# A change to a kernel

A Trainium2 kernel in Tile. Each change is traced through the code before it is run; then its result is given, and at the end why.

## The inputs

From the reference program:

~~~python
kernel_name = 'mk_adj_preln_d2_adj_512_dbc679'
def setup_inputs(seed: int = 0):
    np.random.seed(seed)
    _w = jnp.asarray
    def _rec_inputs():
        import jax
        import jax.numpy as jnp
        _gk = jax.random.key(seed)
        x = -0.0002928 + 1 * jax.random.normal(jax.random.fold_in(_gk, 1), (4096, 512), jnp.float32)
        _a = jax.random.bernoulli(jax.random.fold_in(_gk, 2), 0.0078125, (4096, 4096))
        _a = jnp.logical_or(_a, jnp.swapaxes(_a, -1, -2))
        _a = jnp.logical_or(_a, jnp.eye(4096, dtype=bool))
        _af = _a.astype(jnp.float32)
        _af = _af * jax.random.uniform(jax.random.fold_in(_gk, 3), (4096, 4096), jnp.float32, 0.05, 5.41998)
        adj = _af
        return x, adj
    x, adj = _rec_inputs()
    def _L0_gnn_setup():
        import jax, jax.numpy as jnp
        import numpy as np
        N = 8192
        D = 512
        key = jax.random.key(seed)
        ks = jax.random.split(key, 6)
        s = 1.0 / np.sqrt(D)
        return {'x': jax.random.normal(ks[0], (N, D), jnp.float32), 'spatial_encoding': jax.random.normal(ks[1], (N, N), jnp.float32), 'edge_encoding': jax.random.normal(ks[2], (N, N), jnp.float32), 'Wq': jax.random.normal(ks[3], (D, D), jnp.float32) * s, 'bq': jnp.zeros((D,), jnp.float32), 'Wk': jax.random.normal(ks[4], (D, D), jnp.float32) * s, 'bk': jnp.zeros((D,), jnp.float32), 'Wv': jax.random.normal(ks[5], (D, D), jnp.float32) * s, 'bv': jnp.zeros((D,), jnp.float32)}
    _L0_gnn_all = _L0_gnn_setup()
    _L0_gnn_in = {k: v for k, v in _L0_gnn_all.items() if k in ('Wq', 'bq', 'Wk', 'bk', 'Wv', 'bv', )}
    del _L0_gnn_all
    def _L1_gnn_setup():
        import jax, jax.numpy as jnp
        import numpy as np
        N, IN_DIM, OUT_DIM, NHEAD = (4096, 512, 64, 8)
        LK_ALPHA = 0.2
        EPS = 1e-06
        NEG_FILL = -32768.0
        key = jax.random.key(seed)
        kx, kw, ka1, ka2, kg = jax.random.split(key, 5)
        x = jax.random.normal(kx, (N, IN_DIM), dtype=jnp.float32)
        lim_w = 1.414 * np.sqrt(6.0 / (IN_DIM + OUT_DIM * NHEAD))
        W = jax.random.uniform(kw, (IN_DIM, OUT_DIM * NHEAD), minval=-lim_w, maxval=lim_w, dtype=jnp.float32)
        lim_a = 1.414 * np.sqrt(6.0 / (OUT_DIM + NHEAD))
        a1 = jax.random.uniform(ka1, (OUT_DIM, NHEAD), minval=-lim_a, maxval=lim_a, dtype=jnp.float32)
        a2 = jax.random.uniform(ka2, (OUT_DIM, NHEAD), minval=-lim_a, maxval=lim_a, dtype=jnp.float32)
        adj = (jax.random.uniform(kg, (N, N)) < 0.05).astype(jnp.float32)
        adj = jnp.maximum(adj, jnp.eye(N, dtype=jnp.float32))
        graph = adj
        mask = adj.astype(bool)
        a_ln = jnp.ones((OUT_DIM,), dtype=jnp.float32)
        b_ln = jnp.zeros((OUT_DIM,), dtype=jnp.float32)
        return {'x': x, 'graph': graph, 'mask': mask, 'W': W, 'a1': a1, 'a2': a2, 'a_ln': a_ln, 'b_ln': b_ln}
    _L1_gnn_all = _L1_gnn_setup()
    _L1_gnn_in = {k: v for k, v in _L1_gnn_all.items() if k in ('W', 'a1', 'a2', 'a_ln', 'b_ln', )}
    del _L1_gnn_all
    return {
        "x": x,
        "adj": adj,
        "L0_gnn_Wq": _L0_gnn_in["Wq"],
        "L0_gnn_bq": _L0_gnn_in["bq"],
        "L0_gnn_Wk": _L0_gnn_in["Wk"],
        "L0_gnn_bk": _L0_gnn_in["bk"],
        "L0_gnn_Wv": _L0_gnn_in["Wv"],
        "L0_gnn_bv": _L0_gnn_in["bv"],
        "L1_gnn_W": _L1_gnn_in["W"],
        "L1_gnn_a1": _L1_gnn_in["a1"],
        "L1_gnn_a2": _L1_gnn_in["a2"],
        "L1_gnn_a_ln": _L1_gnn_in["a_ln"],
        "L1_gnn_b_ln": _L1_gnn_in["b_ln"],
    }
~~~

## The kernel

This version passes the check below. Parts that the changes do not touch are left out, as marked.

~~~python
import math
from contextlib import ExitStack
import concourse.bass as bass
import concourse.tile as tile
from concourse import mybir
from concourse.bass import ts
from concourse.masks import make_identity
from concourse._compat import with_exitstack
F32 = mybir.dt.float32
BF16 = mybir.dt.bfloat16
AF = mybir.ActivationFunctionType
ALU = mybir.AluOpType
# ... lines 13 to 15 left out
P = 128
N = 4096
D = 512
NH = 8
HD = 64
NB = N // P
SB = 4
NS = NB // SB
KC = D // P
# ... lines 25 to 30 left out
GC = 512
NI = N // GC
# ... lines 33 to 87 left out
):
# ... lines 89 to 114 left out
    q_d = dram.tile([NI, P, 7, KC // 2, GC // 2], F32, name="q_d")
    vt_d = dram.tile([NB // 2, P, 3, D // 2], F32, name="vt_d")
    x1_d = dram.tile([NI, 2, P, SB, 2, P], F32, name="x1_d")
# ... lines 118 to 122 left out
    own_d = dram.tile([NI, P, SB, 2, 2, P], F32, name="own_d")
# ... lines 124 to 128 left out
    def inverse_root(engine, pool, v, n, name):
# ... lines 130 to 134 left out
        seq(engine.tensor_scalar(w, w, -0.5, 1.5, ALU.mult, ALU.add))
# ... lines 136 to 162 left out
    def attention_vectors(prod):
        prod = prod.rearrange("p (h e) -> p h e", e=HD)
        for e in range(2):
            seq(nc.vector.tensor_scalar_mul(aa[e], aa[e], SLOPE))
            seq(nc.vector.tensor_mul(prod, aa[e], over_heads(bln2_sb)))
            seq(nc.vector.tensor_reduce(at_b[:, e, :], prod, AX.X, ALU.add))
            seq(nc.vector.tensor_mul(aa[e], aa[e], over_heads(aln_sb)))
        seq(nc.vector.tensor_scalar(bln2_sb, bln2_sb, 2.0, -1.0, ALU.mult, ALU.add))
    def group_constants():
# ... lines 172 to 182 left out
        for e in range(2):
# ... lines 184 to 186 left out
            seq(nc.vector.tensor_reduce(mine[:, e : e + 1], block, AX.X, ALU.add))
# ... lines 188 to 191 left out
            seq(nc.vector.scalar_tensor_tensor(
                back[:, e, 0:HD], bln2_sb, one, back[:, e, 0:HD], ALU.mult, ALU.add
            ))
    prep = ctx.enter_context(tc.tile_pool(name="prep", bufs=1))
    HW = D // 2 + NH
    w1_sb = prep.tile([P, KC, 2, HW], F32, name="w1_sb")
# ... lines 198 to 201 left out
    def center_weights():
        for g in range(2):
            w = w1_sb[:, :, g, 0 : D // 2].rearrange("p k (h e) -> p k h e", e=HD)
            m = prep.tile([P, KC, NH // 2], F32, name="w1m", tag="w1m", bufs=1)
            yield
            seq(nc.vector.tensor_reduce(m, w, AX.X, ALU.add))
# ... lines 208 to 211 left out
    def weigh_weights():
        for k in range(KC):
            for e in range(2):
                for g in range(2):
                    yield
                    t = prep.tile([P, NH // 2, HD], F32, name="prod", tag="prod", bufs=2)
# ... lines 218 to 222 left out
                    seq(nc.vector.tensor_reduce(
                        w1_sb[:, k, g, first : first + NH // 2], t, AX.X, ALU.add
                    ))
    def normalize_rows(ic, rows):
        mv = prep.tile([P, SB, 2], F32, name="lmv", tag="lmv", bufs=1)
        state = {}
        def stats(b):
            means(prep, [rows[:, k, :] for k in range(SB)], "l", mv, range(b, b + 2))
        def deviations():
            v = prep.tile([P, SB], F32, name="lv", tag="lv", bufs=1)
            seq(nc.gpsimd.tensor_scalar_add(v, mv[:, :, 1], LN_EPS))
            r = inverse_root(nc.gpsimd, prep, v, SB, "l")
            shift = prep.tile([P, SB], F32, name="shift", tag="shift", bufs=1)
# ... lines 236 to 255 left out
    with tc.tile_pool(name="rows_in", bufs=2) as rows_in, tc.tile_pool(
        name="early", bufs=2
    ) as early, tc.tile_pool(name="kv", bufs=1) as kv:
        aa.extend(kv.tile([P, NH, HD], F32, name=f"a{e}_sb") for e in (1, 2))
        v = kv.tile([P, NB, D], F32, name="v")
        TILES = [(ic, jt) for ic in range(NI) for jt in range(NB)]
        n_tiles = len(TILES)
        raws, queries_of = {}, {}
        def load_blocks(t, rows):
            for q in range(SB):
                seq(nc.sync.dma_start(
                    out=t[q * R : (q + 1) * R],
                    in_=rows[:, ts(q, P)].rearrange("(m r) c -> r m c", r=R),
                ))
        def turn_blocks(t, raw, c):
            seq(nc.vector.transpose(t.rearrange("p (m r) -> p m r", r=R), raw[:, :, ts(c, R)]))
        def load_adj0(s):
            ic, jt = TILES[s]
            ag = rows_in.tile([P, GC // R, P], F32, name="ag", tag="ag", bufs=2)
            load_blocks(ag, adj[ts(ic, GC), ts(jt // SB, GC)])
            for c in range(SB):
                raws[s + c] = ag
        FACTORS = ("B21", "B11", "T1", "T2", "B22", "T3", "T4")
        def load_chunk(ic, queue, factors=range(7)):
            loaded = queries_of.setdefault(ic, [])
            for f in factors:
                qt = early.tile([P, GC], F32, name="qt", tag="qt", bufs=11)
                seq(queue.dma_start(out=qt, in_=q_d[ic, :, f].rearrange("p k i -> p (k i)")))
                loaded.append(qt)
        H = GC // 2
        def side_b(ic, name):
            q = queries_of[ic][FACTORS.index(name)]
            return [q[:, ts(k, H)] for k in range(2)]
        def side_a(sb, pair, name):
            h, sums = hidden_of[sb]
            if name[0] == "A":
                f = ("A11", "A12", "A22").index(name)
                h = h.rearrange("p a b -> p (a b)").rearrange("p (f k t r) -> p f k t r", k=2, t=2, r=P)
                return [h[:, f, k, pair, :] for k in range(2)]
            return [sums[:, int(name[1]) - 1, k, pair, :] for k in range(2)]
        hidden_of = {}
        def hidden_tiles(sb):
            hidden_of[sb] = (
                kv.tile([P, KC, GC], F32, name="hT", tag="hT", bufs=2),
                kv.tile([P, 4, KC // 2, 2, P], F32, name="hS", tag="hS", bufs=2),
            )
            return hidden_of[sb]
        def load_hidden(sb):
            h, sums = hidden_tiles(sb)
            flat = "p a b c d -> p (a b c d)"
            seq(nc.sync.dma_start(
                out=h.rearrange("p a b -> p (a b)")[:, 0 : 3 * GC], in_=h_d[sb].rearrange(flat)
            ))
            seq(nc.sync.dma_start(out=sums.rearrange(flat), in_=s_d[sb].rearrange(flat)))
        with tc.tile_pool(name="proj_v", bufs=1) as pv, tc.tile_pool(
            name="proj_c", bufs=1
        ) as pc, tc.tile_pool(name="proj", bufs=2) as work, tc.tile_pool(name="proj_ps", bufs=2, space=PSUM) as psum:
# ... lines 313 to 318 stand in the diff
                    seq(nc.sync.dma_start(out=xt[:, b, :], in_=x[ts(sb * SB + b, P), :]))
                return xt
            def normalize(xt):
                mv = means(work, [xt[:, b, :] for b in range(SB)], "h")
                var = work.tile([P, SB], F32, name="hv", tag="hv", bufs=1)
                seq(nc.vector.tensor_scalar_add(var, mv[:, :, 1], LN_EPS))
                rstd = inverse_root(nc.vector, work, var, SB, "h")
                for b in range(SB):
                    seq(nc.vector.tensor_scalar(
                        xt[:, b, :], xt[:, b, :], mv[:, b, 0:1], rstd[:, b : b + 1],
                        ALU.subtract, ALU.mult,
                    ))
            mvs = {}
            def stats(sb, *blocks):
                if sb not in mvs:
                    mvs[sb] = work.tile([P, SB, 2], F32, name="hmv", tag="hmv", bufs=2)
                means(work, [xts[sb][:, b, :] for b in range(SB)], "h", mvs[sb], blocks)
            def normalize_ahead(sb):
                mv = mvs.pop(sb)
                var = work.tile([P, SB], F32, name="hv", tag="hv", bufs=1)
                seq(nc.gpsimd.tensor_scalar_add(var, mv[:, :, 1], LN_EPS))
                rstd = inverse_root(nc.gpsimd, work, var, SB, "h")
                shift = work.tile([P, SB], F32, name="hs", tag="hs", bufs=1)
                seq(nc.gpsimd.tensor_mul(shift, mv[:, :, 0], rstd))
                seq(nc.gpsimd.tensor_scalar_mul(shift, shift, -1.0))
                for b in range(SB):
                    seq(nc.scalar.activation(
                        xts[sb][:, b, :], xts[sb][:, b, :], AF.Identity,
                        scale=rstd[:, b : b + 1], bias=shift[:, b : b + 1],
                    ))
            def hidden(sb, xt):
                h, sums = hidden_tiles(sb)
                for k in range(KC):
                    pt = psum.tile([P, 512], F32, name="pt", tag="pt", bufs=4)
                    for b in range(SB):
                        seq(nc.tensor.transpose(pt[:, ts(b, P)], xt[:, b, ts(k, P)], ident))
                    seq(nc.scalar.activation(
                        rows_of_sources(h[:, k, :]),
                        pt.rearrange("p (q c r) -> p q c r", c=SB, r=R), AF.Relu,
                    ))
                a = h.rearrange("p k (t j r) -> p k t j r", j=2, r=P)
                a = {f"{j + 1}{k + 1}": a[:, 2 * k : 2 * k + 2, :, j, :]
                     for j in range(2) for k in range(2)}
                seq(nc.gpsimd.tensor_add(sums[:, 0], a["21"], a["22"]))
                seq(nc.gpsimd.tensor_sub(sums[:, 1], sums[:, 0], a["11"]))
                seq(nc.gpsimd.tensor_sub(sums[:, 2], a["11"], a["21"]))
                seq(nc.gpsimd.tensor_sub(sums[:, 3], a["12"], sums[:, 1]))
                for f, name in enumerate(("11", "12", "22")):
                    for k in range(2):
                        seq(nc.sync.dma_start(out=h_d[sb, :, f, k], in_=a[name][:, k]))
                flat = "p a b c d -> p (a b c d)"
                seq(nc.sync.dma_start(out=s_d[sb].rearrange(flat), in_=sums.rearrange(flat)))
# ... lines 371 to 393 left out
            def seven(sides, weights, operands, out_of, add_bias, between):
                seen = set()
                banks = {}
                for stage_ in STAGES:
                    for u in range(2):
                        for bank, a, b, start, to in stage_:
# ... lines 400 to 414 left out
                            else:
                                seen.add((to, u))
# ... lines 417 to 419 left out
            def values_of(sb, between):
                def add_bias(o, m, to, u):
                    seq(nc.vector.tensor_add(o, m, bv_sb[:, ts(int(to[1]) - 1, H)]))
                seven(
                    hidden_sides(sb), wv, lambda a, b, k, u: (a[:, k, u, :], b[:, k, :]),
                    lambda to, u: v[:, sb * SB + 2 * u + int(to[0]) - 1, ts(int(to[1]) - 1, H)],
                    add_bias, between,
                )
                for pair in range(SB // 2):
                    one, two = v[:, sb * SB + 2 * pair, :], v[:, sb * SB + 2 * pair + 1, :]
                    b11, b12, b21, b22 = one[:, 0:H], one[:, H:D], two[:, 0:H], two[:, H:D]
                    t = early.tile([P, 3, H], F32, name="tv", tag="tv", bufs=2)
                    seq(nc.gpsimd.tensor_sub(t[:, 0], b12, b11))
                    seq(nc.gpsimd.tensor_sub(t[:, 1], b22, b12))
                    seq(nc.gpsimd.tensor_sub(b12, b22, t[:, 0]))
                    seq(nc.gpsimd.tensor_sub(t[:, 2], b21, b12))
                    seq(nc.sync.dma_start(
                        out=vt_d[sb * (SB // 2) + pair].rearrange("p f d -> p (f d)"),
                        in_=t.rearrange("p f d -> p (f d)"),
                    ))
            half_scale = 0.5 / math.sqrt(D)
            def queries(sb, between):
                qs = pc.tile([P, KC, GC], F32, name="qs", tag="qs", bufs=1)
                def out_of(to, u):
                    o = 2 * (int(to[1]) - 1) + u
                    return qs[:, o, :].rearrange("p (q t j r) -> p j t q r", t=2, j=2, r=R)[:, int(to[0]) - 1]
                def add_bias(o, m, to, u):
                    n = 2 * (int(to[1]) - 1) + u
                    seq(nc.vector.tensor_scalar_add(
                        o, m.rearrange("p (t q r) -> p t q r", t=2, r=R), c_sb[:, n : n + 1]
                    ))
                seven(
                    hidden_sides(sb), wa, lambda a, b, k, u: (b[:, k, ts(u, P)], a[:, k]),
                    out_of, add_bias, between,
                )
                ts4 = prep.tile([P, SB, KC // 2, H], F32, name="ts4", tag="x1", bufs=1)
                t = [ts4[:, e] for e in range(4)]
                b = {f"{k + 1}{i + 1}": qs[:, 2 * k : 2 * k + 2, ts(i, H)]
                     for i in range(2) for k in range(2)}
                seq(nc.gpsimd.tensor_sub(t[0], b["12"], b["11"]))
                seq(nc.gpsimd.tensor_sub(t[1], b["22"], t[0]))
                seq(nc.gpsimd.tensor_sub(t[2], b["22"], b["12"]))
                seq(nc.gpsimd.tensor_sub(t[3], b["21"], t[1]))
                for f, name in enumerate(FACTORS):
                    seq(nc.sync.dma_start(
                        out=q_d[sb, :, f], in_=b[name[1:]] if name[0] == "B" else t[int(name[1]) - 1]
                    ))
            def room(first, blocks, m):
                return v[:, first : first + blocks, :].rearrange(
                    "p b d -> p (b d)"
                ).rearrange("p (m c) -> p m c", m=m)
            raw = {"q": room(16, KC, GC // R), "k": room(20, KC, GC // R)}
# ... lines 472 to 478 stand in the diff
            load_blocks(raw["q"], wqT)
            load_blocks(raw["k"], wkT)
            seq(nc.sync.dma_start(out=wk_rows, in_=wkT.rearrange("(k p) o -> p k o", p=P)))
            normalize(xts[0])
            wv = weight_sums(wv_sb, [
                pv.tile([P, 2, H], F32, name=f"wvt{e}") for e in range(3)
            ])
            hidden(0, xts.pop(0))
            xts[2] = load_x(2)
            seq(nc.scalar.dma_start(out=bv_sb, in_=bv[None, :].to_broadcast([P, D])))
            seq(nc.scalar.dma_start(out=bq_sb, in_=bq[None, :].to_broadcast([P, D])))
            load_vectors()
            def turn_weights(name, c):
                turn_blocks(turned[name][:, c, :], raw[name], c)
            def calls(f, *each):
                return [lambda a=a: f(*a) for a in each]
            values_of(0, calls(stats, (1, 0, 1), (1, 2, 3)) + [lambda: normalize_ahead(1)])
            for c in range(SB):
                turn_weights("q", c)
            hidden(1, xts.pop(1))
            xts[3] = load_x(3)
            seq(nc.gpsimd.tensor_mul(
                wk_rows, wk_rows, bq_sb.unsqueeze(1).to_broadcast([P, KC, D])
            ))
            values_of(1, calls(turn_weights, *(("k", c) for c in range(SB))))
            seq(nc.vector.tensor_reduce(c_sb, wk_rows, AX.X, ALU.add))
            seq(nc.vector.tensor_scalar_mul(c_sb, c_sb, half_scale))
            stats(2, *range(SB))
            normalize_ahead(2)
            attention_vectors(v[:, 15, :])
            for k in range(KC):
                pa_ps = psum.tile([P, 512], F32, name="pa", tag="XZ"[k % 2], bufs=2)
                for c in range(SB):
                    seq(nc.tensor.matmul(
                        pa_ps, turned["q"][:, c, ts(k, P)], turned["k"][:, c, :],
                        start=c == 0, stop=c == SB - 1,
                    ))
                seq(nc.scalar.activation(a_sb[:, k, :], pa_ps, AF.Identity, scale=half_scale))
            wa = weight_sums(a_sb, [
                early.tile([P, GC], F32, name="at", tag="qt", bufs=11).rearrange("p (k c) -> p k c", k=2)
                for _ in range(3)
            ])
            for k in range(KC):
                seq(nc.sync.dma_start(
                    out=w1_sb[:, k, :, 0 : D // 2], in_=two_halves(w1[ts(k, P), :])
                ))
            def aside():
                for work_of in (group_constants, center_weights, weigh_weights):
                    yield from work_of()
            rest = aside()
            def go_on():
                next(rest, None)
# ... lines 531 to 559 left out
        with tc.tile_pool(name="turns", bufs=6) as turns, tc.tile_pool(
            name="attn", bufs=2
        ) as work, tc.tile_pool(name="attn_ps", bufs=2, space=PSUM) as psum:
            later = {}
            turned, probs, sums, rows_of, totals = {}, {}, {}, {}, {}
            xz = psum.tile([P, 2, H], F32, name="XZ", tag="XZ", bufs=1)
            def load_sums(s):
                tv[s] = early.tile([P, 3, H], F32, name="tv", tag="tv", bufs=2)
# ... lines 568 to 571 left out
            tv, factors, rests = {}, {}, []
# ... lines 573 to 577 left out
            def for_layer_1(s):
# ... lines 579 to 583 left out
                seq(nc.vector.scalar_tensor_tensor(gs, ng, G_MASKED / NEG_BIG, aT, ALU.mult, ALU.add))
# ... lines 585 to 632 left out
            def weighted(s, *which):
                ic, jt = TILES[s]
                for i, u in which:
                    if jt == 0 and u == 0:
                        sums.setdefault(ic, {})[i] = psum.tile(
                            [P, 2, H], F32, name=f"M{i}", tag=f"M{i}", bufs=1
                        )
                    a, b = factors[s][i]
                    seq(nc.tensor.matmul(
                        sums[ic][i][:, u, :], a[:, ts(u, P)], b,
                        start=jt == 0 and u == 0, stop=jt == NB - 2,
                        skip_group_check=u == 1,
                    ))
            def stage(s, n, w):
                if n == 0:
                    w["x"] = xz[:, 1]
                    w["z"] = w["alone"] if "alone" in w else xz[:, 0]
                    product(w["z"], s, "A12", "B21", True)
                    product(w["x"], s, "A11", "B11", True)
                    add_part(s, 0, w["z"])
                    add_part(s, 0, w["x"])
                elif n == 1:
                    product(w["z"], s, "S1", "T1", "alone" in w)
                    product(w["x"], s, "S2", "T2", False)
                    add_part(s + 1, 1, w["z"])
                    add_part(s, 1, w["x"])
                elif n == 2:
                    product(w["z"], s, "S4", "B22", False)
                    product(w["x"], s, "S3", "T3", False)
                    add_part(s, 1, w["z"])
                    exponent0(s)
                    add_part(s + 1, 1, w["x"])
                else:
                    product(w["x"], s, "A22", "T4", False)
                    add_part(s + 1, 0, w["x"])
                    exponent0(s + 1)
            def chunk_end(s, ic):
                rows = prep.tile([P, SB, D], F32, name="x1", tag="x1", bufs=1)
                c11, c12, c21, c22 = [
                    rows[:, 2 * j : 2 * j + 2, ts(f, H)] for j in range(2) for f in range(2)
                ]
                m = sums[ic]
                copy, add = nc.scalar.copy, nc.vector.tensor_add
                def divide():
                    for b in range(SB):
                        seq(nc.scalar.activation(
                            rows[:, b, :], rows[:, b, :], AF.Identity,
                            scale=rows_of[ic][:, b : b + 1],
                        ))
                    seq(nc.gpsimd.dma_start(
                        out=rows, in_=x[ts(ic, GC), :].rearrange("(b p) d -> p b d", p=P),
                        accum_op=ALU.add,
                    ))
# ... lines 686 to 691 stand in the diff
                    then((add, c21, c22, m[4]), (add, c22, c22, m[5])),
                    then((add, c12, c12, m[6]), (add, c21, c21, m[6])),
                    then((add, c22, c22, m[6]), (add, c12, c12, m[3])),
                ])
                tasks = normalize_rows(ic, rows)
                if ic + 1 < NI:
                    for d, f, *a in [(1, divide)] + tasks:
                        later.setdefault(s + 2 * d, []).append(lambda f=f, a=a: f(*a))
                else:
                    last_tasks.extend(tasks)
                    rests.append(divide)
            def total_of_rows(ic):
                if ic + 1 < NI:
                    pt4 = psum.tile([P, 2, H], F32, name="pt4", tag="M6", bufs=1)[:, 0, 0:SB]
                else:
                    pt4 = xz[:, 0, 0:SB]
                total = totals.pop(ic)
                for b in range(SB):
                    seq(nc.tensor.matmul(
                        pt4[:, b : b + 1], total[:, ts(b, P)], ones, start=True, stop=True
                    ))
                rows_of[ic] = work.tile([P, SB], F32, name="rinv", tag="rinv", bufs=2)
                seq(nc.vector.reciprocal(rows_of[ic], pt4))
                seq(nc.vector.tensor_tensor(low0, low0, pt4, ALU.min))
                seq(nc.vector.tensor_tensor(high0, high0, pt4, ALU.max))
            ends = []
            for s in range(2):
                swap(s)
            load_sums(0)
            w = {"alone": psum.tile([P, 2, H], F32, name="z0", tag="M3", bufs=1)[:, 0]}
            for n, (f, s) in enumerate(((swap, 2), (for_layer_1, 2), (swap, 3), (for_layer_1, 3))):
                stage(0, n, w)
                f(s)
            pair_sums(0)
            for s in range(2):
                later.setdefault(2 * s, []).append(lambda s=s: for_layer_1(s))
            def end():
                if ends:
                    ends.pop(0)()
            for s in range(0, n_tiles, 2):
                ic, jt = TILES[s]
                more, ahead = s + 2 < n_tiles, s + 4 < n_tiles
                last_pair = jt + 2 == NB
                if s % SB == 2 and s + 6 < n_tiles:
                    load_adj0(s + 6)
                if s % SB == 0 and s + SB < n_tiles:
                    load_hidden(TILES[s + SB][1] // SB)
                if more:
                    load_sums(s + 2)
                if jt == 16 and ic + 1 < NI:
                    load_chunk(ic + 1, nc.sync, range(0, 4))
                weighted(s, (1, 0), (1, 1), (7, 0))
                if last_pair:
                    chunk_end(s, ic)
                w = {}
                if more:
                    stage(s + 2, 0, w)
                end()
                weighted(s, (7, 1), (2, 0), (2, 1), (4, 0))
                if ahead:
                    swap(s + 4)
                    for_layer_1(s + 4)
                if more:
                    stage(s + 2, 1, w)
                end()
                weighted(s, (4, 1), (5, 0), (5, 1))
                if more:
                    stage(s + 2, 2, w)
                if jt == NB - 4 and ic + 1 < NI:
# ... lines 761 to 766 stand in the diff
                    for_layer_1(s + 5)
                if more:
                    stage(s + 2, 3, w)
                if last_pair:
                    end()
                    end()
                if more:
# ... lines 774 to 783 stand in the diff
    ) as inputs, tc.tile_pool(name="gat", bufs=1) as gat, tc.tile_pool(
        name="ga", bufs=2
    ) as work, tc.tile_pool(name="ga_ps", bufs=2, space=PSUM) as psum:
        accs = psum.tile([P, 2, GC], F32, name="accs", tag="accs", bufs=1)
        JB = 4
        STEPS = [(ic, hg, jt) for ic in range(NI) for hg in range(NH // HG) for jt in range(NB)]
        n_steps = len(STEPS)
        inverses = gat.tile([P, NI, 2, 2, 2, 4], F32, name="inverses")
        loads, logits, groups = {}, {}, {}
        later = {}
        z1_lefts = [gat.tile([P, GC], BF16, name=f"z1_left{k}") for k in range(2)]
        for z in z1_lefts:
            seq(nc.vector.memset(z, 0.0))
        def load_adj(q):
            ic, _, jt = STEPS[q * JB]
            z2 = inputs.tile([P, JB * P], BF16, name="z2", tag="z2", bufs=2)
            seq(nc.sync.dma_start(
                out=z2, in_=z2_d[:, STEPS[q * JB][1], jt * P : (jt + JB) * P]
            ))
            ng = inputs.tile([P, JB, GC], BF16, name="nb", tag="nb", bufs=2)
            seq(nc.sync.dma_start(
                out=ng, in_=nT_d[jt : jt + JB, :, ts(ic, GC)].rearrange("t p i -> p t i")
            ))
            nx = inputs.tile([P, JB, GC], BF16, name="nx", tag="nx", bufs=2)
            for r in range(2):
                seq(nc.sync.dma_start(
                    out=nx[ts(r, HD)],
                    in_=nT_d[jt : jt + JB, ts(1 - r, HD), ts(ic, GC)].rearrange("t p i -> p t i"),
                ))
            g = adjs.tile([P, JB, GC], F32, name="g", tag="g", bufs=2)
            seq(nc.sync.dma_start(
                out=g, in_=gT_d[jt : jt + JB, :, ts(ic, GC)].rearrange("t p i -> p t i")
            ))
            loads[q] = (g, (ng, nx), z2)
        def cols(ic, hg):
            rows = slice(ic * GC, (ic + 1) * GC)
            return rows, slice(hg * HG * HD, (hg + 1) * HG * HD)
        def open_group(n, queue):
            ic, hg, _ = STEPS[n]
            z1_left = z1_lefts[(2 * ic + hg) % 2]
            for first in (0, HD):
                rows = slice(first, first + 6)
                seq(queue.dma_start(out=z1_left[rows, :], in_=z1_d[rows, hg, ts(ic, GC)]))
            z1 = inputs.tile([P, GC], BF16, name="z1", tag="z1", bufs=2)
            seq(queue.dma_start(out=z1, in_=z1_d[:, hg, ts(ic, GC)]))
            u4 = inputs.tile([P, 2, GC], F32, name="u4", tag="u4", bufs=2)
            groups[ic, hg] = {"z1": z1, "z1_left": z1_left, "u4": u4}
            load_u4(n, 0, queue)
        def load_u4(n, e, queue):
            ic, hg, _ = STEPS[n]
            seq(queue.dma_start(
                out=groups[ic, hg]["u4"][:, e, :].rearrange("p (b i) -> p b i", i=P),
                in_=u4_d[ic * SB : (ic + 1) * SB, hg * HG + 1 + 2 * e, :]
# ... lines 837 to 878 left out
        def right_leaky(n):
# ... lines 880 to 883 left out
            for e in (1, 0):
                h = hg * HG + 1 + 2 * e
                seq(nc.vector.scalar_tensor_tensor(
                    t[:, 2 + e, :], u4[:, e, :], at2m[:, jt, h : h + 1], right[e], ALU.max, ALU.add
# ... lines 888 to 905 left out
        def finish(n, ic, hg):
# ... lines 907 to 911 left out
            def copies():
                seq(nc.scalar.copy(ob[:, 0, :], accs[:, 0, :]))
# ... lines 914 to 928 left out
            def divide(hf, ks=range(2)):
                v = grp.pop("pt")
                for k in ks:
                    of = v[:, k - ks[0]]
                    rinv = inverses[:, ic, hg, hf, k].rearrange("p (b h) -> p b h", h=2)
                    seq(nc.vector.reciprocal(rinv, of[:, :, :, HD]))
                    seq(nc.vector.tensor_mul(
                        y[:, 2 * k : 2 * k + 2, hf], of[:, :, :, 0:HD],
                        rinv.unsqueeze(3).to_broadcast([P, 2, 2, HD]),
# ... lines 938 to 940 left out
            def add(t, what):
# ... lines 942 to 946 left out
                seq(nc.gpsimd.dma_start(out=to, in_=ap, accum_op=ALU.add))
            def onto(t, other):
                seq(nc.gpsimd.dma_start(out=flat(t), in_=flat(other), accum_op=ALU.add))
# ... lines 950 to 989 left out
            for d, f in (
                (5, lambda: add(y, own_d)), (8, room), (8, negative), (9, positive),
                (10, lambda: exp_of(flat(grp["e"]))), (12, lambda: onto(grp["e"], y)),
                (15, lambda: add(grp["e"], x1_d)), (21, close),
            ):
                later.setdefault((n + d, "end"), []).append(f)
# ... lines 996 to 1034 left out
        def variance(r):
# ... lines 1036 to 1040 left out
            v = prep.tile([P, NH], F32, name="var", tag="var", bufs=2)
            root = prep.tile([P, NH], F32, name="pw", tag="pw", bufs=2)
            deviating[r] = v, root
            seq(nc.vector.tensor_reduce(v, sqs[:, r % 2], AX.X, ALU.add))
            seq(nc.gpsimd.tensor_scalar_max(root, v, 1e-30))
            seq(nc.gpsimd.tensor_tensor(root, root, mhalf[:, 0:NH], ALU.pow))
        def standardize(r):
            ic, b = r // SB, r % SB
            v, root = deviating.pop(r)
            q = prep.tile([P, NH], F32, name="nq", tag="nq", bufs=1)
            w = prep.tile([P, NH], F32, name="nw", tag="nw", bufs=1)
            seq(nc.vector.tensor_mul(q, root, v))
            seq(nc.vector.scalar_tensor_tensor(w, q, -0.5, root, ALU.mult, ALU.mult))
            seq(nc.vector.scalar_tensor_tensor(w, w, 1.5, q, ALU.add, ALU.mult))
            seq(nc.vector.tensor_scalar_add(w, w, STD_EPS))
            seq(nc.vector.reciprocal(v, w))
            if b == 0:
                nX.append(gat.tile([P, SB, NH, HD], F32, name=f"nX{ic}"))
                owns[ic] = chunk_tile("own")
                states[ic] = prep.tile([P, SB, 2, NH], F32, name="at", tag="at", bufs=2)
# ... lines 1061 to 1076 left out
        def split(ic):
            at = states.pop(ic)
            chunk = slice(ic * SB, (ic + 1) * SB)
            at1s = prep.tile([P, NH, SB], F32, name="at1s", tag="at1s", bufs=2)
            at2c = prep.tile([P, SB, NH], F32, name="at2c", tag="at2c", bufs=1)
            rests = [
                prep.tile([P, SB, NH], F32, name="rest", tag="rest", bufs=2) for _ in range(2)
# ... lines 1084 to 1101 left out
            for i in range(3):
                for e in range(2):
                    left = rests[e] if i else lefts_of[e]
# ... lines 1105 to 1107 left out
                    if i < 2:
                        yield lambda e=e, i=i, left=left: seq(nc.vector.tensor_sub(
                            by_groups(rests[e]), by_groups(left), piece(e, i)
# ... lines 1111 to 1116 left out
        def sides(ic, b, tag="r1"):
            m = one_bank(tag)
            r = ic * SB + b
            for kind in range(4):
                seq(nc.tensor.matmul(
                    m[:, ts(kind, P)], parts[:, b, kind].rearrange("p h r -> p (h r)"),
                    ident_b, start=True, stop=True,
                ))
            zc = prep.tile([P, 4, P], BF16, name="zc", tag="zc", bufs=4)
            seq(nc.scalar.copy(zc.rearrange("p k c -> p (k c)"), m))
            seq(nc.sync.dma_start(out=z2_d[:, :, ts(r, P)], in_=zc[:, 0:2, :]))
            for g in range(2):
                seq(nc.sync.dma_start(
                    out=sources_of_rows(z1_d[:, g, ts(ic, GC)])[:, b],
                    in_=zc[:, 2 + g, :].rearrange("p (q r) -> p q r", r=R),
                ))
        def fours(ic, tag="r1"):
            m = one_bank(tag)[: SB * NH, 0:P]
            seq(nc.tensor.transpose(m, at1ss[ic].rearrange("p h b -> p (h b)"), ident))
            u4c = prep.tile([SB * NH, P], F32, name="u4c", tag="u4c", bufs=2)
            seq(nc.scalar.copy(u4c, m))
            rows = slice(ic * SB, (ic + 1) * SB)
            seq(nc.sync.dma_start(
                out=u4_d[rows].rearrange("q h (c r) -> q (h c) r", r=R).rearrange("q x r -> x q r"),
                in_=u4c.rearrange("x (q r) -> x q r", r=R),
            ))
        def store_own(ic, q):
            seq(nc.sync.dma_start(
                out=own_d[ic].rearrange("(c r) b g f d -> b r c (g f d)", r=R)[q],
                in_=owns[ic][ts(q, R)],
            ))
        at_blocks, at1ss = {}, {}
        def at_block(r, f, *a):
            at_blocks.setdefault(r, []).append(lambda: f(*a))
        def first_group():
            open_group(0, nc.sync)
            load_u4(0, 1, nc.sync)
        for ic in range(NI):
            k = SB * ic
            for q in range(SB):
                at_block(k + 5 + q // 2, store_own, ic, q)
            at_block(k + 6, ones_in, ic)
            if ic >= 2:
                at_block(k - 7, load_normalized, ic)
            if ic + 1 == NI:
                break
            places = (k + 6, k + 7, (k + 8, 3), k + 8) if ic + 2 < NI else (
                k + 6, (k + 7, 2), (k + 7, 5), k + 7)
            for b in range(SB):
                at_block(places[b], sides, ic, b)
            if ic + 2 < NI:
                at_block((k + 7, 3), fours, ic)
            else:
                at_block(k + 7, fours, ic, "r0")
        for ic in range(NI - 1):
# ... lines 1172 to 1177 stand in the diff
            load_normalized(ic)
        for r in range(-1, NB):
            if r + 1 < NB:
                turn(r + 1)
            if r >= 0:
                project(r)
                variance(r)
            if r >= 1:
                standardize(r - 1)
            for f in at_blocks.pop(r, []):
                f()
        for r in sorted(at_blocks):
            for f in at_blocks.pop(r):
                at_step(r - NB + 2, f)
        later[0, "mid"] = [lambda: standardize(NB - 1)]
        def some_of(pieces, count):
            for _, f in zip(range(count), pieces):
                f()
        def split_last():
            pieces = split(NI - 1)
            for n in range(2, 10):
                later.setdefault((n, "end"), []).append(lambda: some_of(pieces, 2))
        later[1, "end"] = [split_last]
        for b in range(SB):
            later.setdefault((10 + 2 * b, "mid"), []).append(lambda b=b: sides(NI - 1, b))
        later[18, "mid"] = [lambda: fours(NI - 1)]
        left_sums(0)
        left_relu(0)
        def extra(n, place):
            for f in later.pop((n, place), []):
                f()
        last_in = []
        for n in range(n_steps + 4):
            q = n // JB + 1
            if n == n_steps:
                last_in.append(work.tile([P, HG, GC], F32, name="t", tag="t", bufs=6))
                for k, ap in enumerate((own_d[NI - 1, :, :, 1], x1_d[NI - 1, 1])):
                    seq(nc.sync.dma_start(
                        out=last_in[0][:, 2 * k : 2 * k + 2, :].rearrange("p f c -> p (f c)")
                        .rearrange("p (b d) -> p b d", b=SB),
                        in_=ap.rearrange("p b f d -> p b (f d)"),
                    ))
            if n % JB == 0 and q < n_steps // JB:
                load_adj(q)
            if n + 10 < n_steps and STEPS[n + 10][2] == 0:
                open_group(n + 10, nc.sync)
            if n + 6 < n_steps and STEPS[n + 6][2] == 0:
                load_u4(n + 6, 1, nc.sync)
            if n < n_steps:
                sums(n)
            for f in left.pop(n, []):
                f()
            if n + 1 < n_steps:
# ... lines 1231 to 1254 left out
            extra(n, "end")
        ends = work.tile([P, 4], F32, name="ends", tag="ends", bufs=1)
        nc.vector.tensor_reduce(ends[:, 0:1], low0, AX.X, ALU.min)
        of_all = inverses.rearrange("p i g f k q -> p (i g f k q)")
        nc.vector.tensor_reduce(ends[:, 1:2], of_all, AX.X, ALU.max)
        nc.vector.tensor_reduce(ends[:, 2:3], high0, AX.X, ALU.max)
        nc.vector.tensor_reduce(ends[:, 3:4], of_all, AX.X, ALU.min)
        good = work.tile([P, 5], F32, name="good", tag="good", bufs=1)
        nc.vector.tensor_scalar(good[:, 0:1], ends[:, 0:1], TINY, None, ALU.is_ge)
        nc.vector.tensor_scalar(good[:, 1:2], ends[:, 1:2], 1.0 / TINY, None, ALU.is_le)
        nc.vector.tensor_scalar(good[:, 2:3], ends[:, 2:3], HUGE0, None, ALU.is_le)
        nc.vector.tensor_scalar(good[:, 3:4], ends[:, 3:4], 1.0 / HUGE1, None, ALU.is_ge)
        nc.vector.tensor_scalar_mul(ends[:, 0:1], ends[:, 0:1], SPREAD)
        nc.vector.tensor_tensor(good[:, 4:5], ends[:, 2:3], ends[:, 0:1], ALU.is_le)
# ... lines 1269 to 1295 left out
):
# ... lines 1297 to 1327 left out
    with tc.tile_pool(name="kv", bufs=1) as kv:
        kT = kv.tile([P, KC, N], F32, name="kT")
        v = kv.tile([P, NB, D], F32, name="v")
        with tc.tile_pool(name="proj_c", bufs=1) as pc, tc.tile_pool(
            name="proj", bufs=2
        ) as work, tc.tile_pool(name="proj_ps", bufs=2, space=PSUM) as psum:
# ... lines 1334 to 1339 left out
            bv_sb = pc.tile([P, D], F32, name="bv_sb")
            nc.scalar.dma_start(out=bq_sb, in_=bq.rearrange("(k p) -> p k", p=P))
            nc.scalar.dma_start(out=bk_sb, in_=bk.rearrange("(k p) -> p k", p=P))
            nc.scalar.dma_start(out=bv_sb, in_=bv[None, :].to_broadcast([P, D]))
            half_scale = 0.5 / math.sqrt(D)
            for sb in range(NS):
                hT = relu_layernorm_T(x, sb, work, psum)
                qs = work.tile([P, KC, SB * P], F32, name="qs", tag="qs", bufs=2)
                for o in range(KC):
# ... lines 1349 to 1353 left out
                    nc.vector.tensor_scalar(
                        qs[:, o, :], pq, bq_sb[:, o : o + 1], half_scale, ALU.add, ALU.mult
# ... lines 1356 to 1367 left out
                for c in range(SB):
# ... lines 1369 to 1373 left out
                    nc.vector.tensor_add(v[:, sb * SB + c, :], pv, bv_sb)
        with tc.tile_pool(name="attn", bufs=2) as work, tc.tile_pool(
            name="attn_ps", bufs=2, space=PSUM
        ) as psum:
            def load(i):
                s = work.tile([P, N], F32, name="s", tag="s", bufs=3)
                nc.sync.dma_start(out=s, in_=adj[ts(i, P), :])
                qt = work.tile([P, KC, P], F32, name="qt", tag="qt", bufs=2)
                nc.sync.dma_start(out=qt, in_=q_d[i])
                xi = work.tile([P, D], F32, name="xi", tag="xi", bufs=3)
                nc.sync.dma_start(out=xi, in_=x[ts(i, P), :])
                return s, qt, xi
            def scores(s, qt):
                m8 = work.tile([P, NC], F32, name="m8", tag="m8", bufs=2)
                for c in range(NC):
                    ps = psum.tile([P, 512], F32, name="ps", tag="ps", bufs=3)
                    for k in range(KC):
                        nc.tensor.matmul(
                            ps, qt[:, k, :], kT[:, k, ts(c, 512)], start=k == 0, stop=k == KC - 1
                        )
                    nc.vector.tensor_tensor_reduce(
                        out=s[:, ts(c, 512)], in0=ps, in1=s[:, ts(c, 512)], scale=2.0, scalar=LOWEST,
                        op0=ALU.add, op1=ALU.max, accum_out=m8[:, c : c + 1],
# ... lines 1397 to 1400 left out
            def weighted_values(i, s, xi, total):
                rinv = work.tile([P, 1], F32, name="rinv", tag="rinv", bufs=2)
                nc.vector.reciprocal(rinv, total)
# ... lines 1404 to 1411 left out
                for g in range(NC):
# ... lines 1413 to 1416 left out
                    if g % 2:
                        nc.scalar.copy(pT, pt)
# ... lines 1419 to 1425 left out
                nc.vector.scalar_tensor_tensor(o, acc, rinv, xi, ALU.mult, ALU.add)
# ... lines 1427 to 1444 left out
    with tc.tile_pool(name="gat_c", bufs=1) as pc, tc.tile_pool(name="gat_w", bufs=2) as work, tc.tile_pool(
        name="gat_ps", bufs=2, space=PSUM
    ) as psum:
# ... lines 1448 to 1467 left out
        for sb in range(NS):
            hT = relu_layernorm_T(x1_d, sb, work, psum)
            pr = psum.tile([3 * NH, SB * P], F32, name="pr", tag="pr", bufs=2)
            for c in range(SB):
# ... lines 1472 to 1493 left out
                for a, to in ((a1_sb, at1[:, b, :]), (a2_sb, at2)):
                    prod = work.tile([P, D], F32, name="prod", tag="prod", bufs=3)
                    nc.gpsimd.tensor_mul(prod, y, a)
                    nc.vector.tensor_reduce(to, heads(prod), AX.X, ALU.add)
# ... lines 1498 to 1505 left out
            nc.scalar.copy(rows[:, ts(sb, SB * P)], pr)
        nc.vector.tensor_scalar_mul(at1s, at1, SLOPE)
    with tc.tile_pool(name="ga", bufs=2) as work, tc.tile_pool(name="ga_ps", bufs=2, space=PSUM) as psum:
# ... lines 1509 to 1520 left out
        def leaky(n, c):
# ... lines 1522 to 1531 left out
            nc.vector.scalar_tensor_tensor(t, pb, at1[:, i, h : h + 1], t, ALU.add, ALU.max)
        def weigh(n):
# ... lines 1534 to 1537 left out
            nc.vector.tensor_tensor_reduce(
                out=t, in0=t, in1=blocks[i]["neg"], scale=1.0, scalar=LOWEST,
                op0=ALU.add, op1=ALU.max, accum_out=mx,
# ... lines 1541 to 1543 left out
        def finish(i):
# ... lines 1545 to 1549 left out
            nc.vector.scalar_tensor_tensor(e, e, -1.0, b["x"], ALU.add, ALU.add)
            nc.vector.scalar_tensor_tensor(e, y, 0.0, e, ALU.max, ALU.add)
# ... lines 1552 to 1560 left out
        for n, (i, h) in enumerate(ITEMS):
# ... lines 1562 to 1581 left out
            for g in range(NC):
# ... lines 1583 to 1586 left out
                nc.scalar.copy(pT, pt)
# ... lines 1588 to 1593 left out
            rinv = work.tile([P, 1], F32, name="rinv1", tag="rinv1", bufs=2)
            nc.vector.reciprocal(rinv, total)
            nc.vector.scalar_tensor_tensor(
                blocks[i]["y"][:, ts(h, HD)], acc, rinv, nX[:, i, ts(h, HD)], ALU.mult, ALU.add
# ... lines 1598 to 1634 left out
~~~

## The check

Each version is built for the chip and then run in the instruction-level simulator with its race detector on. The run must end, and the outputs must be finite and agree with the reference within bounds. A version can fail by a data race, a semaphore race, a deadlock, NaN or inf, wrong values, a read of memory that it has not written, or a refusal by the build. The simulator fills memory that was never written with NaN and refuses most reads of bytes that still belong to an earlier tile. Tile gives a tile its slot at its first write; tiles of one tag take their slots in the order in which the code first writes them, while other ready work may be reordered; a deadlock over slots is found when the kernel is built.

## Change 1, to the kernel above

~~~diff
--- before.py
+++ after.py
@@ -313,6 +313,7 @@
             wv_sb = pv.tile([P, KC, D], F32, name="wv_sb")
             a_sb = pc.tile([P, KC, D], F32, name="a_sb")
             c_sb = pc.tile([P, KC], F32, name="c_sb")
+            bv_sb = early.tile([P, D], F32, name="bv_sb", tag="qt", bufs=11)
             def load_x(sb):
                 xt = rows_in.tile([P, SB, D], F32, name="xt", tag="ag", bufs=2)
                 for b in range(SB):
@@ -472,7 +473,6 @@
             turned = {"q": v[:, 24:28, :], "k": v[:, 28:32, :]}
             wk_rows, bq_sb = v[:, 8:12, :], v[:, 14, :]
             xts = {0: load_x(0)}
-            bv_sb = early.tile([P, D], F32, name="bv_sb", tag="qt", bufs=11)
             for k in range(KC):
                 seq(nc.sync.dma_start(out=wv_sb[:, k, :], in_=wvT[ts(k, P), :]))
             xts[1] = load_x(1)
@@ -686,6 +686,13 @@
                 def then(*pairs):
                     return lambda: [seq(f(*a)) for f, *a in pairs]
                 ends.extend([
+                    then((copy, c11, m[1]), (copy, c12, m[1])),
+                    then((add, c22, c11, m[7])),
+                    then((add, c11, c11, m[2]), (add, c21, c22, m[4]),
+                         (add, c12, c12, m[5]), (add, c22, c22, m[5])),
+                    then((add, c12, c12, m[3]), (add, c12, c12, m[6]),
+                         (add, c21, c21, m[6]), (add, c22, c22, m[6])),
+                ] if ic + 1 == NI else [
                     then((copy, c11, m[1])),
                     then((add, c22, c11, m[7])),
                     then((add, c12, c11, m[5]), (add, c11, c11, m[2])),
@@ -761,6 +768,9 @@
                     load_chunk(ic + 1, nc.sync, range(4, 7))
                 if jt == 0 and ic:
                     total_of_rows(ic - 1)
+                if not more:
+                    end()
+                    total_of_rows(ic)
                 weighted(s, (3, 0), (3, 1), (6, 0), (6, 1))
                 if ahead:
                     swap(s + 5)
@@ -774,10 +784,6 @@
                     pair_sums(s + 2)
                 for f in later.pop(s, []):
                     f()
-            total_of_rows(NI - 1)
-            while ends:
-                end()
-            rests[0]()
     nX = []
     with tc.tile_pool(name="ga_g", bufs=2) as adjs, tc.tile_pool(
         name="ga_in", bufs=2
@@ -1172,6 +1178,7 @@
             at_block(SB * ic + 4, split_all, ic)
         for d, f, *a in last_tasks:
             at_block(1 + d, f, *a)
+        at_block(0, rests[0])
         at_block(12, first_group)
         at_block(14, load_adj, 0)
         for ic in range(2):
~~~

### Trace

1. The diff, hunk by hunk.
- Hunks 1 and 2: the `bv_sb` tile() call (tag "qt", bufs=11, [128, 512] fp32) moves above `load_x`; its DMA stays.
- Hunk 3: for ic = 7, `chunk_end` queues four groups of copies and adds on `rows` (tag "x1", bufs=1), reading PSUM tiles m[1] to m[7].
- Hunk 4: at s = 254, an extra `end()` and `total_of_rows(7)` come before `weighted(s, (3, 0), (3, 1), (6, 0), (6, 1))`; this touches `xz[:, 0, 0:4]`, `totals`, `rinv`, `low0`, `high0`.
- Hunk 5: the trailing `total_of_rows(NI - 1)`, the `while ends` drain and `rests[0]()` are removed.
- Hunk 6: `rests[0]` (`divide` for ic = 7) runs at block 0 of the later phase; it reads `rows_of[7]` and rewrites `rows`.

2. Hunks 1 and 2. Does the slot order of "qt" change? A slot is given at the first write, which is still `nc.scalar.dma_start(out=bv_sb, ...)` after `load_x(2)`. That write precedes `values_of(0, ...)`, the first reader, and the three "at" tiles. The name is assigned in the same scope, so `add_bias` still resolves it. The slot order is the same as before.

3. Counting `end()` calls. `n_tiles` = 8 × 32 = 256 and s runs 0, 2, ..., 254. `not more` needs s + 2 ≥ 256, so only s = 254 (ic = 7, jt = 30). Trips s = 0 and s = 128 meet no new line. At s = 30, 62, ..., 222 the list is the old one of five groups: four are popped in the trip (two plain calls, two under `last_pair`) and the fifth at the first `end()` of the next trip. So `ends` is empty when `chunk_end(254, 7)` adds G1 to G4. The trip at s = 254 traces:
- `weighted` (1,0), (1,1), (7,0); `end()` pops G1, which reads m[1], complete.
- `weighted` (7,1), (2,0), (2,1), (4,0); `end()` pops G2, which reads m[7], complete.
- `weighted` (4,1), (5,0), (5,1); the new `end()` pops G3, which reads m[2], m[4], m[5], all complete.
- `weighted` (3,·), (6,·); `end()` pops G4, which reads m[3], m[6], complete. The last `end()` finds the list empty.

Nothing is left for the removed drain, and no group reads a partial sum.

4. Arithmetic. Old list: c11 = m1+m2; c12 = m1+m5+m6+m3; c22 = m1+m7+m5+m6; c21 = m1+m7+m4+m6. New list: G1 sets c11 = c12 = m1. G2 sets c22 = m1+m7, with c11 not yet holding m2. G3 gives c11 = m1+m2, then c21 = c22+m4 = m1+m7+m4, taken before `(add, c22, c22, m[5])`, then c12 = m1+m5 and c22 = m1+m7+m5. G4 gives c12 = m1+m5+m3+m6, c21 = m1+m7+m4+m6, c22 = m1+m7+m5+m6. All four match, apart from the fp32 order of m3 and m6 in c12. Each quarter is written before its first read. Each add has one PSUM input, within the limit that the Trainium skill, PSUM — Partial Sum Buffer, gives for VectorE. Shapes are [128, 2, 256] on both sides.

5. PSUM banks. Each M tile is 2 × 256 × 4 = 2048 bytes, one bank; seven of them plus XZ make 8 banks, unchanged. ScalarE reads M1 twice in G1 while TensorE goes on in M7 and M2, different banks. In G3 VectorE reads M2, M4, M5 while TensorE writes XZ, M3, M6. Every read is traced after the last matmul into its tile, so Tile orders it behind that matmul.

6. `total_of_rows(7)` moved earlier. Is `totals[7]` final? With `more` false, no `stage` runs in trip 254. The last `exponent0(255)` belongs to `stage(254, 3)` and `pair_sums(254)`, both in trip 252. The lines that fill `totals` are left out. In trip 254 the only calls passed over are `weighted`, `end` and `later.pop(254)`; the printed `later` entries are `for_layer_1` at 0 and 2, and `divide` and normalize tasks placed from chunk ends such as s = 222. None of the printed ones touches `totals`.

7. The XZ bank. `pt4 = xz[:, 0, 0:SB]` takes four matmuls with `start=True`. The Trainium skill, PSUM — Partial Sum Buffer, says such a start clears the written-bits of the whole bank but no data. Is a group open in XZ? Its last group ended at `product(w["x"], 254, "A22", "T4", False)` in trip 252, and nothing accumulates there later. Columns 0 to 3 keep their data for `reciprocal`. M3 and M6, still accumulating, lie in other banks, so their bits survive.

8. `rinv`, tag "rinv", bufs=2. rinv(7) needs the slot of rinv(5). Its last reader is `divide` for ic = 5, placed at s = 190 + 2 = 192, long before 254. rinv(6) is written at s = 224 and read at `later.pop(224)`. A slot is free when `reciprocal` first writes rinv(7).

9. Hunk 6, the moved `divide`. Its operands: `rows` comes from `prep`, opened by `ctx.enter_context`, so it outlives the attention block; `x` is a DRAM input. The scale is `rows_of[ic][:, b : b + 1]`, and `rows_of[7]` was made by `work.tile([P, SB], F32, name="rinv", ...)` inside `total_of_rows`, where `work` is the pool "attn". That pool closes at the end of its `with` block, just before `nX = []`. In the passing code `rests[0]()` stood inside the block, as the last line. Now it runs in `for f in at_blocks.pop(r, [])` at r = 0, after `load_normalized`, `turn(0)`, `turn(1)`, `project(0)` and `variance(0)`, inside the `with` of "ga_g", "ga_in", "gat", "ga".

10. Does any line keep rinv(7) alive? No copy of it into `prep` appears in the diff. The name `work` is rebound, but the closure holds the old tile object through `rows_of`. So four ScalarE activations read a tile whose pool has already been exited and whose release was tied to its accessors inside that scope. The pool's SBUF range is handed to the new pools, whose tiles (`z1_lefts` with their memsets, loads) are written from the start of the phase. The Trainium skill does not say how the builder treats an access to a tile of a closed pool. Two ends follow from the printed lines: the trace is stopped at this use after release, or the read goes through with no valid owner of those 16 bytes per partition.

11. Remaining order. `divide` at block 0 precedes the `last_tasks` at 1 + d, so the normalize steps would still follow it on `rows`. Whether `load_normalized` reads anything of chunk 7 early is in lines left out; its call for ic = 7 is placed at k − 7 = 21.

12. Weighing. Steps 2 to 8 close: slot order, `end()` count, sums, banks and `totals` hold. The one fault found is the read of rinv(7) after the "attn" pool has closed, present on every schedule because it lies in the traced program. It is met first while the kernel is traced, where a pool's released tile is most likely refused. Second in rank is a simulator stop on bytes owned by another tile, then a race with the new pools' writes. A pass would need the release to stretch over the late read, which no printed line provides. The forecast is a refusal at build.

Verdict before the run: the build refuses it (chance of passing: 12 in 100).

### Result

The version deadlocked.

~~~text
DeadlockException: Deadlock detected!
  line 1638, in kernel: with tile.TileContext(nc) as tc:
~~~

## Trying a fix

Steps 9 and 10 found it; the DeadlockException at line 1638 fits. `at_block(0, rests[0])` likely makes the tiles of a later pool on bytes of "attn" wait for `divide`, queued behind their writers. `rinv(7)` needs storage outliving "attn"; `prep`'s "var" slots do, without adding space.

~~~diff
--- before.py
+++ after.py
@@ -718,5 +718,8 @@
                         pt4[:, b : b + 1], total[:, ts(b, P)], ones, start=True, stop=True
                     ))
-                rows_of[ic] = work.tile([P, SB], F32, name="rinv", tag="rinv", bufs=2)
+                if ic + 1 < NI:
+                    rows_of[ic] = work.tile([P, SB], F32, name="rinv", tag="rinv", bufs=2)
+                else:
+                    rows_of[ic] = prep.tile([P, SB], F32, name="rlast", tag="var", bufs=2)
                 seq(nc.vector.reciprocal(rows_of[ic], pt4))
                 seq(nc.vector.tensor_tensor(low0, low0, pt4, ALU.min))
~~~

The last reciprocal lands in `prep`, so closing "attn" no longer depends on the late `divide`. Its 16 bytes fit a "var" slot of 32. `variance(0)` takes the second slot, and `divide` at block 0 frees the first before `variance(1)` writes, so no new cycle appears. Left-out uses of "var", a left-out rebinding of `rows_of`, or a second fault hidden by the deadlock remain possible; the closed-pool use is the clearest cause. Chance of passing: 82 in 100.

The patched version passed the check.

The run confirms that an owner outside "attn" ends the deadlock, and the outputs agree with the reference; the patched version was not run on a chip. It does not show which later tile waited: the order that closes the cycle rests on the body of `seq`, which is left out. Other uses of "var" may also stand in left-out lines. The patch cures the fault and keeps the late `divide`, at the price of a shared "var" slot.

## Why change 1 failed

The rule: by default, every tile of a pool on the bytes of a released pool waits for all uses of that released pool's tiles, and such a use may stand after the `with` block of its pool, since scheduling comes when the `TileContext` is left. It is Tile's rule for a pool on a released pool's bytes, with the check's word that slot deadlocks are found at build. Before the change `rests[0]()` was the last line inside "attn", so every printed reader preceded the next pools' writes. After it, the four `activation` calls that read `rows_of[7]` follow those writes in program order. A write to a tile of a later pool on bytes of "attn" waits for these calls, and where they are held behind that write, neither can go first.

On a chip. The build stops while the instructions are being ordered, so no program exists and nothing reaches a chip.

The trace in hindsight. Steps 9 and 10 found the faulty read; step 10 chose the wrong consequences. It said the tile's "release was tied to its accessors inside that scope" and that "Two ends follow from the printed lines". It assumed the release stops at the `with` exit. Scheduling happens only when the `TileContext` is left, so the late `activation` calls count as accessors and hold the bytes.

Step 12 came close, "A pass would need the release to stretch over the late read", but treated that stretch only as a way to pass, and said that "no printed line provides" it, although the late read itself does. It did not ask what waits for the release. The printed order pointed to it: writes into the new pools come before `at_blocks.pop(r, [])` at r = 0. Step 12 also placed the stop "while the kernel is traced"; the exception comes from scheduling, on leaving the context.

Step 3 miscounts the old list: the code queues six groups, not five, so four are popped in the trip and the last two at the two plain `end()` calls of the next trip. `ends` is still empty before `chunk_end(254, 7)`, so the conclusion of step 3 stands. The counts in steps 4, 5 and 8 recount correctly. The read of foreign bytes and the race, ranked lower, were further supposed effects of the same late read; the build stopped before any run, so neither was met.

To carry over. When a change defers a closure past the end of a pool's `with` block, list the pool of every tile it captures. For a tile of the closed pool, check whether writes into the next pools, ordered before the late read, wait for that tile's release; that points to a deadlock at build.
